# A change to a kernel

A Trainium2 kernel in Tile for eight cores. Each change is traced through the code before it is run; then its result is given, and at the end why.

## The inputs

From the reference program:

~~~python
kernel_name = 'mk_adaln_d1_jaxref_r8_7e01bd'
~~~

The reference program's inputs, by name, type and shape, before any split over the cores:

~~~text
L0_attn_x: bfloat16 [16, 256, 256]
L0_attn_w_qkv: bfloat16 [768, 256]
L0_attn_b_qkv: bfloat16 [768]
L0_attn_w_o: bfloat16 [256, 256]
L0_attn_b_o: bfloat16 [256]
L0_ffn_router_w: bfloat16 [8, 256]
L0_ffn_gate_w: bfloat16 [8, 512, 256]
L0_ffn_up_w: bfloat16 [8, 512, 256]
L0_ffn_down_w: bfloat16 [8, 256, 512]
L0_c: bfloat16 [16, 256]
L0_wmod: bfloat16 [256, 1536]
~~~

## The kernel

This version passes the check below.

~~~python
from concourse import mybir
from concourse.masks import make_identity, make_upper_triangular
BF = mybir.dt.bfloat16
F32 = mybir.dt.float32
I32 = mybir.dt.int32
ACT = mybir.ActivationFunctionType
ALU = mybir.AluOpType
X = mybir.AxisListType.X
P = 128
E = 8
EULER = 2.718281828459045
def input_shard_spec():
    rows = ("core_a", "core_b", "hbm")
    return {"L0_attn_x": (rows, None, None), "L0_c": (rows, None)}
def kernel(tc, ins, outs):
    nc = tc.nc
    V, S, G, T, SY = nc.vector, nc.scalar, nc.gpsimd, nc.tensor, nc.sync
    x, c = ins["L0_attn_x"], ins["L0_c"]
    wqkv, bqkv = ins["L0_attn_w_qkv"], ins["L0_attn_b_qkv"]
    wo, bo = ins["L0_attn_w_o"], ins["L0_attn_b_o"]
    rw, gw, uw, dw = (ins["L0_ffn_router_w"], ins["L0_ffn_gate_w"], ins["L0_ffn_up_w"], ins["L0_ffn_down_w"])
    wmod = ins["L0_wmod"]
    out = outs[0]
    with (
        tc.sbuf_pool(name="const", bufs=1) as cp,
        tc.sbuf_pool(name="work", bufs=2) as wp,
        tc.psum_pool(name="ps", bufs=2) as pp,
    ):
        def ps(tag, dt=F32):
            return pp.tile([P, 512 if dt == F32 else 1024], dt, name=f"ps{tag}" + ("" if dt == F32 else "h"), tag=tag, bufs=4 if tag == "A" else 2)
        x_sb = cp.tile([P, 4, 256], BF, name="x_sb")
        xv = x[:, :, :].rearrange("b (n p) d -> p (b n) d", p=P)
        SY.dma_start(out=x_sb[:, 0:2, :], in_=xv[:, 0:2, :])
        cT = cp.tile([P, 2, 2], BF, name="cT")
        for b in range(2):
            S.dma_start(out=cT[:, :, b], in_=c[b, :].rearrange("(k p) -> p k", p=P), allow_slow_non_contiguous=True)
        wT = cp.tile([P, 2, 768], BF, name="wT")
        SY.dma_start_transpose(out=wT[:], in_=wqkv[:, :])
        wm = [cp.tile([P, 2, 512], BF, name=f"wm{i}") for i in range(3)]
        wmv = wmod[:, :].rearrange("(k p) m -> p k m", p=P)
        S.dma_start(out=wm[0][:], in_=wmv[:, :, 0:512])
        S.dma_start(out=x_sb[:, 2:4, :], in_=xv[:, 2:4, :])
        qkb = cp.tile([P, 2, 4], F32, name="qkb")
        qkb0 = cp.tile([P, 2, 4], BF, name="qkb0")
        V.memset(qkb0[:], 0.0)
        bqk = bqkv[0:512].rearrange("(w t j r) -> j r w t", w=2, t=4, j=4)
        for j in range(4):
            G.dma_start(out=qkb0[32 * j : 32 * j + 16, :, :], in_=bqk[j], allow_slow_non_contiguous=True)
        wo_n = cp.tile([P, 2, 256], BF, name="wo_n")
        S.dma_start(out=wo_n[:], in_=wo[:, :].rearrange("(k p) d -> p k d", p=P))
        for i in range(1, 3):
            S.dma_start(out=wm[i][:], in_=wmv[:, :, 512 * i : 512 * i + 512])
        bo_c = cp.tile([P, 2], BF, name="bo_c")
        S.dma_start(out=bo_c[:], in_=bo[:].rearrange("(k p) -> p k", p=P), allow_slow_non_contiguous=True)
        bv_bc = cp.tile([P, 256], BF, name="bv_bc")
        S.dma_start(out=bv_bc[:], in_=bqkv[512:768].unsqueeze(0).to_broadcast([P, 256]))
        rw_n = cp.tile([8, 256], BF, name="rw_n")
        S.dma_start(out=rw_n[:], in_=rw[:, :])
        gT, uT, dT = [], [], []
        for e in range(E):
            for lst, nm, src, shp in ((gT, "g", gw, [P, 2, 512]), (uT, "u", uw, [P, 2, 512]), (dT, "d", dw, [P, 4, 256])):
                t = cp.tile(shp, BF, name=f"{nm}T{e}")
                SY.dma_start_transpose(out=t[:], in_=src[e])
                lst.append(t)
        wqk = cp.tile([P, 2, 2, 16, 32], BF, name="wqk")
        V.memset(wqk[:], 0.0)
        ident = cp.tile([P, P], BF, name="ident")
        make_identity(nc, ident[:])
        identf = cp.tile([P, P], F32, name="identf")
        V.tensor_copy(identf[:], ident[:])
        upper = cp.tile([P, P], BF, name="upper")
        make_upper_triangular(nc, upper[:])
        onesq = cp.tile([P, P], BF, name="onesq")
        V.memset(onesq[:], 1.0)
        io32 = cp.tile([P, P], I32, name="io32")
        G.iota(io32[:], [[1, P]], base=1, channel_multiplier=0)
        iota1 = cp.tile([P, P], BF, name="iota1")
        V.tensor_copy(iota1[:], io32[:])
        tri = cp.tile([P, 8, 8], F32, name="tri")
        V.memset(tri[:], 0.0)
        for e in range(1, 8):
            V.memset(tri[:, e, 0:e], 1.0)
        mhalf = cp.tile([P, 2], F32, name="mhalf")
        V.memset(mhalf[:], -0.5)
        eul = cp.tile([P, 16], F32, name="eul")
        V.memset(eul[:], EULER)
        vp = [cp.tile([P, 2, 16, 17], BF, name=f"vp{b}") for b in range(2)]
        for b in range(2):
            V.memset(vp[b][:, :, :, 16:17], 1.0)
        one16 = cp.tile([P, 1], F32, name="one16")
        V.tensor_reduce(one16[:], ident[:, 16:P:32], X, ALU.add)
        V.tensor_copy(qkb[:, 0], qkb0[:, 0])
        V.tensor_scalar(qkb[:, 1], qkb0[:, 1], one16[:], None, ALU.add)
        scf = cp.tile([P, 2, 2], F32, name="scf")
        sch = cp.tile([P, 2, 2], BF, name="sch")
        scl = cp.tile([P, 2, 2], BF, name="scl")
        S.activation(scf[:], cT[:], ACT.Silu)
        S.preload_act_table(ACT.Exp)
        V.tensor_copy(sch[:], scf[:])
        V.tensor_tensor(scl[:], scf[:], sch[:], ALU.subtract)
        parts = [(k, s) for k in range(2) for s in (sch, scl)]
        mods = []
        for i in range(3):
            pm = ps("C")
            for m in range(4):
                for n, (k, sc) in enumerate(parts):
                    T.matmul(pm[:, 2 * m : 2 * m + 2], lhsT=wm[i][:, k, 128 * m : 128 * m + 128], rhs=sc[:, k, :], start=n == 0, stop=n == 3)
            md = cp.tile([P, 2, 2, 2], F32, name=f"mod{i}")
            V.tensor_copy(md[:], pm[:, 0:8].rearrange("p (w k b) -> p w k b", w=2, k=2))
            mods.append(md)
        sa, ca, ga_r, sb, cb, gb_r = (mods[i][:, j] for i in range(3) for j in range(2))
        c1 = cp.tile([P, 2, 2, 2], F32, name="c1")
        V.tensor_scalar(c1[:, 0], ca, 1.0, None, ALU.add)
        V.tensor_scalar(c1[:, 1], cb, 1.0, None, ALU.add)
        sh = (sa, sb)
        gab = cp.tile([P, 2, 2, 2], F32, name="gab")
        gaa = cp.tile([P, 2, 2, 2], F32, name="gaa")
        gas = cp.tile([P, 2, 2, 2], F32, name="gas")
        for i, src in enumerate((ga_r, gb_r)):
            V.scalar_tensor_tensor(gaa[:, i], src, -1.0, src, ALU.mult, ALU.max)
            V.tensor_scalar(gas[:, i], src, 0.0, 2.0, ALU.is_ge, ALU.mult)
        V.tensor_scalar(gaa[:], gaa[:], 0.25, None, ALU.max)
        V.scalar_tensor_tensor(gab[:], gas[:], -1.0, gaa[:], ALU.add, ALU.mult)
        ga = gab[:, 0]
        rgc = cp.tile([P, 2, 2], F32, name="rgc")
        V.reciprocal(rgc[:], gab[:, 1])
        gb = cp.tile([P, 2, 256], F32, name="gb")
        rgb = cp.tile([P, 2, 256], F32, name="rgb")
        for dst, src in ((gb, gab[:, 1]), (rgb, rgc[:])):
            pg = ps("A")
            for b in range(2):
                for k in range(2):
                    o = 256 * b + 128 * k
                    T.matmul(pg[:, o : o + 128], lhsT=src[:, k, b : b + 1].to_broadcast([P, P]), rhs=identf[:], start=True, stop=True)
            S.copy(dst[:], pg[:].rearrange("p (b d) -> p b d", b=2))
        for w in range(2):
            for k in range(2):
                V.tensor_copy(wqk[:, w, k, :, 0:16], wT[:, k, 256 * w : 256 * w + 256].rearrange("p (h r) -> p h r", r=16))
        bo1 = cp.tile([P, 2, 256], F32, name="bo1")
        bos = cp.tile([P, 2], F32, name="bos")
        V.tensor_tensor(bo1[:], wo_n[:], bv_bc[:].unsqueeze(1).to_broadcast([P, 2, 256]), ALU.mult)
        V.tensor_reduce(bos[:], bo1[:], X, ALU.add)
        V.tensor_tensor(bos[:], bos[:], bo_c[:], ALU.add)
        bog = cp.tile([P, 2, 2], BF, name="bog")
        V.tensor_tensor(bog[:], ga, bos[:].unsqueeze(2).to_broadcast([P, 2, 2]), ALU.mult)
        woT = []
        for b in range(2):
            wog = wp.tile([P, 2, 256], BF, name="wog")
            for k in range(2):
                V.tensor_scalar(wog[:, k, :], wo_n[:, k, :], ga[:, k, b : b + 1], None, ALU.mult)
            w_ = cp.tile([P, 2, 256], BF, name=f"woT{b}")
            pt = ps("C", BF)
            for t in range(2):
                for k in range(2):
                    T.transpose(pt[:, 256 * t + 128 * k : 256 * t + 128 * k + 128], wog[:, k, 128 * t : 128 * t + 128], ident[:])
            S.copy(w_[:], pt[:, 0:512].rearrange("p (t e) -> p t e", t=2))
            woT.append(w_)
        rT = cp.tile([P, 2, 8], BF, name="rT")
        pr = ps("C", BF)
        for k in range(2):
            T.transpose(pr[:, 8 * k : 8 * k + 8], rw_n[:, 128 * k : 128 * k + 128], ident[0:8, 0:8])
        V.tensor_copy(rT[:], pr[:, 0:16].rearrange("p (k e) -> p k e", k=2))
        def layernorm(b, src, nm):
            st = wp.tile([P, 2, 6], F32, name="st")
            mv = wp.tile([P, 2, 2], F32, name="mv")
            rs = wp.tile([P, 2], F32, name="rs")
            hn = cp.tile([P, 2, 256], BF, name=f"hn{nm}{b}")
            for i in range(2):
                V.bn_stats(st[:, i, :], src[:, i, :])
                V.bn_aggr(mv[:, i, :], st[:, i, :])
            V.tensor_scalar(rs[:], mv[:, :, 1], 1e-5, None, ALU.add)
            G.tensor_tensor(rs[:], rs[:], mhalf[:], ALU.pow)
            for i in range(2):
                V.tensor_scalar(hn[:, i, :], src[:, i, :], mv[:, i, 0:1], rs[:, i : i + 1], ALU.subtract, ALU.mult)
            return hn
        def modulate(dst, src, which, k, b, eng):
            if eng == "act":
                S.activation(dst, src, ACT.Identity, bias=sh[which][:, k, b : b + 1], scale=c1[:, which, k, b : b + 1])
            else:
                V.tensor_scalar(dst, src, c1[:, which, k, b : b + 1], sh[which][:, k, b : b + 1], ALU.mult, ALU.add)
        def transpose_mod(b, hn, which, nm):
            pt = ps("C", BF)
            for k in range(2):
                for i in range(2):
                    T.transpose(pt[:, 256 * k + 128 * i : 256 * k + 128 * i + 128], hn[:, i, 128 * k : 128 * k + 128], ident[:])
            hT = cp.tile([P, 2, 256], BF, name=f"hT{nm}{b}")
            for k in range(2):
                modulate(hT[:, k, :], pt[:, 256 * k : 256 * k + 256], which, k, b, "act" if k == 0 else "dve")
            return hT
        def qkv(b, hT):
            q, k_ = (cp.tile([P, 4, 256], BF, name=f"qk{w}{b}") for w in range(2))
            for hf in range(2):
                for w, o in enumerate((q, k_)):
                    pq = ps("A")
                    for n in range(2):
                        t = 2 * hf + n
                        for k in range(2):
                            T.matmul(pq[:, 256 * n : 256 * n + 256], lhsT=wqk[:, w, k, 4 * t : 4 * t + 4, :], rhs=hT[:, k, :], start=k == 0, stop=k == 1)
                    if w == 0 or b == 1:
                        V.tensor_tensor(o[:, 2 * hf : 2 * hf + 2, :], pq[:].rearrange("p (t q) -> p t q", t=2), qkb[:, w, 2 * hf : 2 * hf + 2].unsqueeze(2).to_broadcast([P, 2, 256]), ALU.add)
                    else:
                        for n in range(2):
                            t = 2 * hf + n
                            S.activation(o[:, t, :], pq[:, 256 * n : 256 * n + 256], ACT.Identity, bias=qkb[:, w, t : t + 1])
            pv = ps("C")
            for i in range(2):
                for k in range(2):
                    T.matmul(pv[:, 256 * i : 256 * i + 256], lhsT=hT[:, k, 128 * i : 128 * i + 128], rhs=wT[:, k, 512:768], start=k == 0, stop=k == 1)
            V.tensor_copy(vp[b][:, :, :, 0:16], pv[:].rearrange("p (i h r) -> p i h r", i=2, r=16))
            return q, k_
        def attention(b, q, k_):
            pts = []
            for h in range(16):
                t, r = h // 4, slice(32 * (h % 4), 32 * (h % 4) + 32)
                sc = ps("A")
                for kt in range(2):
                    T.matmul(sc[:, 256 * kt : 256 * kt + 256], lhsT=k_[r, t, 128 * kt : 128 * kt + 128], rhs=q[r, t, :], start=True, stop=True)
                pT = cp.tile([P, 2, 256], BF, name=f"pT{h}", tag=f"pT{h}", bufs=2)
                S.activation(pT[:], sc[:].rearrange("p (k q) -> p k q", k=2), ACT.Exp, scale=0.25)
                pts.append(pT)
            o_n = cp.tile([P, 2, 16, 16], BF, name=f"on{b}")
            rc = cp.tile([P, 2, 16], F32, name=f"rc{b}")
            for i in range(2):
                po = ps("B")
                pov = po[:, 0:272].rearrange("p (h r) -> p h r", r=17)
                for h in range(16):
                    for kt in range(2):
                        T.matmul(pov[:, h, :], lhsT=pts[h][:, kt, 128 * i : 128 * i + 128], rhs=vp[b][:, kt, h, :], start=kt == 0, stop=kt == 1)
                V.reciprocal(rc[:, i, :], pov[:, :, 16])
                V.tensor_tensor(o_n[:, i], pov[:, :, 0:16], rc[:, i, :].unsqueeze(2).to_broadcast([P, 16, 16]), ALU.mult)
            return o_n, rc
        def attn_out(b, o_n):
            pt = ps("C", BF)
            for k in range(2):
                for i in range(2):
                    T.transpose(pt[:, 256 * k + 128 * i : 256 * k + 128 * i + 128], o_n[:, i, 8 * k : 8 * k + 8, :], ident[:])
            oT = cp.tile([P, 2, 256], BF, name=f"oT{b}")
            V.tensor_copy(oT[:], pt[:, 0:512].rearrange("p (k q) -> p k q", k=2))
            po = ps("C")
            for i in range(2):
                for k in range(2):
                    T.matmul(po[:, 256 * i : 256 * i + 256], lhsT=oT[:, k, 128 * i : 128 * i + 128], rhs=woT[b][:, k, :], start=k == 0, stop=False, skip_group_check=True)
                for k in range(2):
                    o = 256 * i + 128 * k
                    T.matmul(po[:, o : o + 128], lhsT=bog[:, k, b : b + 1].to_broadcast([P, P]), rhs=ident[:], start=False, stop=k == 1, skip_group_check=True)
            x1 = cp.tile([P, 2, 256], F32, name=f"x1{b}")
            V.tensor_tensor(x1[:], po[:].rearrange("p (i d) -> p i d", i=2), x_sb[:, 2 * b : 2 * b + 2, :], ALU.add)
            return x1
        def router(b, h2T):
            pl = ps("C")
            for i in range(2):
                for k in range(2):
                    T.matmul(pl[:, 8 * i : 8 * i + 8], lhsT=h2T[:, k, 128 * i : 128 * i + 128], rhs=rT[:, k, :], start=k == 0, stop=k == 1)
            lg = pl[:, 0:16].rearrange("p (i e) -> p i e", i=2)
            mx = wp.tile([P, 2], F32, name="mx")
            pe = wp.tile([P, 2, 8], F32, name="pe")
            z = wp.tile([P, 2], F32, name="z")
            z9 = wp.tile([P, 2], F32, name="z9")
            a = wp.tile([P, 2, 8, 8], F32, name="cmpa")
            q = wp.tile([P, 2, 8, 8], F32, name="cmpq")
            sx = wp.tile([P, 2, 8], F32, name="sx")
            mask = cp.tile([P, 2, 8], BF, name=f"mask{b}")
            w = cp.tile([P, 2, 8], F32, name=f"w{b}")
            V.tensor_reduce(mx[:], lg, X, ALU.max)
            V.tensor_tensor(pe[:], lg, mx[:].unsqueeze(2).to_broadcast([P, 2, 8]), ALU.subtract)
            G.tensor_tensor(pe[:].rearrange("p i e -> p (i e)"), eul[:], pe[:].rearrange("p i e -> p (i e)"), ALU.pow)
            pj = pe[:].unsqueeze(2).to_broadcast([P, 2, 8, 8])
            pi = pe[:].unsqueeze(3).to_broadcast([P, 2, 8, 8])
            V.tensor_tensor(q[:], pj, pi, ALU.is_equal)
            V.tensor_tensor(a[:], pj, pi, ALU.is_gt)
            V.tensor_tensor(q[:], q[:], tri[:].unsqueeze(1).to_broadcast([P, 2, 8, 8]), ALU.mult)
            V.tensor_reduce(z[:], pe[:], X, ALU.add)
            V.tensor_tensor(a[:], a[:], q[:], ALU.add)
            V.tensor_scalar(z9[:], z[:], 0.9, None, ALU.mult)
            V.tensor_tensor(a[:], a[:], pj, ALU.mult)
            V.reciprocal(z[:], z[:])
            V.tensor_reduce(sx[:], a[:], X, ALU.add)
            V.tensor_tensor(mask[:], sx[:], z9[:].unsqueeze(2).to_broadcast([P, 2, 8]), ALU.is_le)
            V.tensor_tensor(w[:], pe[:], z[:].unsqueeze(2).to_broadcast([P, 2, 8]), ALU.mult)
            V.tensor_tensor(w[:], w[:], mask[:], ALU.mult)
            return w, mask
        def dispatch(b, hn, w, mask):
            pc = ps("C")
            T.matmul(pc[:, 0:16], lhsT=upper[:], rhs=mask[:].rearrange("p i e -> p (i e)"), start=True, stop=False, skip_group_check=True)
            T.matmul(pc[:, 8:16], lhsT=onesq[:], rhs=mask[:, 0, :], start=False, stop=True, skip_group_check=True)
            pos = cp.tile([P, 2, 8], F32, name=f"pos{b}")
            V.tensor_tensor(pos[:], pc[:, 0:16].rearrange("p (i e) -> p i e", i=2), mask[:], ALU.mult)
            sel = cp.tile([P, 2, E, P], BF, name=f"sel{b}")
            hg = cp.tile([P, 2, E, P], BF, name=f"hg{b}")
            for e in range(E):
                for i in range(2):
                    V.tensor_scalar(sel[:, i, e, :], iota1[:], pos[:, i, e : e + 1], None, ALU.is_equal)
                if e % 4 == 3:
                    for k in range(2):
                        pg = ps("A")
                        for i in range(2):
                            T.matmul(pg[:], lhsT=hn[:, i, 128 * k : 128 * k + 128], rhs=sel[:, i, e - 3 : e + 1, :], start=i == 0, stop=i == 1)
                        modulate(hg[:, k, e - 3 : e + 1, :], pg[:].rearrange("p (e s) -> p e s", e=4), 1, k, b, "act" if k == 0 else "dve")
            whl = cp.tile([P, 2, 2, 8], BF, name=f"whl{b}")
            V.tensor_copy(whl[:, :, 0, :], w[:])
            V.tensor_tensor(whl[:, :, 1, :], w[:], whl[:, :, 0, :], ALU.subtract)
            pw = ps("C")
            for e in range(E):
                n = 0
                for i in range(2):
                    for hl in range(2):
                        T.matmul(pw[:, e : e + 1], lhsT=sel[:, i, e, :], rhs=whl[:, i, hl, e : e + 1], start=n == 0, stop=n == 3)
                        n += 1
            ws = cp.tile([P, E], F32, name=f"ws{b}")
            V.tensor_copy(ws[:], pw[:, 0:E])
            selT = cp.tile([P, E, 2, P], BF, name=f"selT{b}")
            for e2 in range(2):
                pt = ps("C", BF)
                for n in range(8):
                    e, i = 4 * e2 + n // 2, n % 2
                    T.transpose(pt[:, 128 * n : 128 * n + 128], sel[:, i, e, :], ident[:])
                V.tensor_copy(selT[:, 4 * e2 : 4 * e2 + 4], pt[:].rearrange("p (e i q) -> p e i q", e=4, i=2))
            return hg, ws, selT
        mine = cp.tile([P, 4, 256], BF, name="mine")
        def ffn(b, hg, ws, selT, x1):
            xg = cp.tile([P, 2, 256], F32, name=f"xg{b}")
            V.tensor_tensor(xg[:], x1[:], rgb[:, b, :].unsqueeze(1).to_broadcast([P, 2, 256]), ALU.mult)
            acc = ps("C")
            T.matmul(acc[:], lhsT=identf[:], rhs=xg[:].rearrange("p i d -> p (i d)"), start=True, stop=False, skip_group_check=True)
            for e in range(E):
                pgu = []
                for wt in (gT[e], uT[e]):
                    pg = ps("A")
                    for m in range(4):
                        for k in range(2):
                            T.matmul(pg[:, 128 * m : 128 * m + 128], lhsT=wt[:, k, 128 * m : 128 * m + 128], rhs=hg[:, k, e, :], start=k == 0, stop=k == 1)
                    pgu.append(pg)
                sg = wp.tile([P, 512], BF, name="sg", bufs=3)
                hh = wp.tile([P, 512], BF, name="hh", bufs=3)
                S.activation(sg[:], pgu[0][:], ACT.Silu)
                V.tensor_tensor(hh[:], sg[:], pgu[1][:], ALU.mult)
                po = ps("B")
                for m in range(4):
                    T.matmul(po[:, 0:256], lhsT=hh[:, 128 * m : 128 * m + 128], rhs=dT[e][:, m, :], start=m == 0, stop=m == 3)
                y = wp.tile([P, 256], BF, name="y", bufs=3)
                S.activation(y[:], po[:, 0:256], ACT.Identity, scale=ws[:, e : e + 1])
                for i in range(2):
                    T.matmul(acc[:, 256 * i : 256 * i + 256], lhsT=selT[:, e, i, :], rhs=y[:], start=False, stop=e == E - 1 and i == 1, skip_group_check=True)
            V.tensor_tensor(mine[:, 2 * b : 2 * b + 2, :], acc[:].rearrange("p (i d) -> p i d", i=2), gb[:, b, :].unsqueeze(1).to_broadcast([P, 2, 256]), ALU.mult)
        hT = []
        for b in range(2):
            hn = layernorm(b, x_sb[:, 2 * b : 2 * b + 2, :], "a")
            hT.append(transpose_mod(b, hn, 0, "a"))
        qk = [qkv(b, hT[b]) for b in range(2)]
        st = []
        for b in range(2):
            o_n, rc = attention(b, *qk[b])
            x1 = attn_out(b, o_n)
            hn = layernorm(b, x1, "f")
            h2T = transpose_mod(b, hn, 1, "f")
            w, mask = router(b, h2T)
            st.append((*dispatch(b, hn, w, mask), x1))
        for b in range(2):
            ffn(b, *st[b])
        every = cp.tile([P, 8, 1024], BF, name="every")
        with tc.collective(replica_groups=[list(range(8))], shared_outs=[every[:]], sems=1) as cc:
            (recv,) = cc.sems
            inc = cc.remote_dma_broadcast_einops(every[:], mine[:].rearrange("p n d -> p (n d)"), remote_sem=recv, repeat="R p f -> S p R f")
            cc.wait_inc(recv, inc, acquire=[every[:]])
        ov = out[:, :, :].rearrange("(r b) (n p) d -> p r (b n) d", r=8, p=P)
        for r in range(8):
            (SY if r % 2 == 0 else S).dma_start(out=ov[:, r], in_=every[:, r, :].rearrange("p (n d) -> p n d", n=4))
~~~

## The check

Each version is built for the chip and then run in the instruction-level simulator with its race detector on. The run must end, and the outputs must be finite and agree with the reference within bounds. A version can fail by a data race, a semaphore race, a deadlock, NaN or inf, wrong values, a read of memory that it has not written, or a refusal by the build. The simulator fills memory that was never written with NaN and refuses most reads of bytes that still belong to an earlier tile. Tile gives a tile its slot at its first write; tiles of one tag take their slots in the order in which the code first writes them, while other ready work may be reordered; a deadlock over slots is found when the kernel is built.

## Change 1, to the kernel above

~~~diff
--- before.py
+++ after.py
@@ -8,7 +8,6 @@
 X = mybir.AxisListType.X
 P = 128
 E = 8
-EULER = 2.718281828459045
 def input_shard_spec():
     rows = ("core_a", "core_b", "hbm")
     return {"L0_attn_x": (rows, None, None), "L0_c": (rows, None)}
@@ -27,7 +26,7 @@
         tc.psum_pool(name="ps", bufs=2) as pp,
     ):
         def ps(tag, dt=F32):
-            return pp.tile([P, 512 if dt == F32 else 1024], dt, name=f"ps{tag}" + ("" if dt == F32 else "h"), tag=tag, bufs=4 if tag == "A" else 2)
+            return pp.tile([P, 512 if dt == F32 else 1024], dt, name=f"ps{tag}" + ("" if dt == F32 else "h"), tag=tag, bufs={"A": 3, "B": 2, "C": 2, "D": 1}[tag])
         x_sb = cp.tile([P, 4, 256], BF, name="x_sb")
         xv = x[:, :, :].rearrange("b (n p) d -> p (b n) d", p=P)
         SY.dma_start(out=x_sb[:, 0:2, :], in_=xv[:, 0:2, :])
@@ -79,11 +78,9 @@
         tri = cp.tile([P, 8, 8], F32, name="tri")
         V.memset(tri[:], 0.0)
         for e in range(1, 8):
-            V.memset(tri[:, e, 0:e], 1.0)
+            V.memset(tri[:, e, 0:e], 1e-30)
         mhalf = cp.tile([P, 2], F32, name="mhalf")
         V.memset(mhalf[:], -0.5)
-        eul = cp.tile([P, 16], F32, name="eul")
-        V.memset(eul[:], EULER)
         vp = [cp.tile([P, 2, 16, 17], BF, name=f"vp{b}") for b in range(2)]
         for b in range(2):
             V.memset(vp[b][:, :, :, 16:17], 1.0)
@@ -124,15 +121,6 @@
         ga = gab[:, 0]
         rgc = cp.tile([P, 2, 2], F32, name="rgc")
         V.reciprocal(rgc[:], gab[:, 1])
-        gb = cp.tile([P, 2, 256], F32, name="gb")
-        rgb = cp.tile([P, 2, 256], F32, name="rgb")
-        for dst, src in ((gb, gab[:, 1]), (rgb, rgc[:])):
-            pg = ps("A")
-            for b in range(2):
-                for k in range(2):
-                    o = 256 * b + 128 * k
-                    T.matmul(pg[:, o : o + 128], lhsT=src[:, k, b : b + 1].to_broadcast([P, P]), rhs=identf[:], start=True, stop=True)
-            S.copy(dst[:], pg[:].rearrange("p (b d) -> p b d", b=2))
         for w in range(2):
             for k in range(2):
                 V.tensor_copy(wqk[:, w, k, :, 0:16], wT[:, k, 256 * w : 256 * w + 256].rearrange("p (h r) -> p h r", r=16))
@@ -160,145 +148,178 @@
         for k in range(2):
             T.transpose(pr[:, 8 * k : 8 * k + 8], rw_n[:, 128 * k : 128 * k + 128], ident[0:8, 0:8])
         V.tensor_copy(rT[:], pr[:, 0:16].rearrange("p (k e) -> p k e", k=2))
-        def layernorm(b, src, nm):
+        def rstd(mv, n, nm):
+            rs = wp.tile([P, n], F32, name=f"rs{nm}")
+            V.tensor_scalar(rs[:], mv[:, :, 1], 1e-5, None, ALU.add)
+            G.tensor_tensor(rs[:], rs[:], mhalf[:, 0:n], ALU.pow)
+            return rs
+        hT = cp.tile([P, 2, 2, 256], BF, name="hT")
+        def layer1(b):
             st = wp.tile([P, 2, 6], F32, name="st")
             mv = wp.tile([P, 2, 2], F32, name="mv")
-            rs = wp.tile([P, 2], F32, name="rs")
-            hn = cp.tile([P, 2, 256], BF, name=f"hn{nm}{b}")
-            for i in range(2):
-                V.bn_stats(st[:, i, :], src[:, i, :])
+            hn = wp.tile([P, 2, 256], BF, name="hn1")
+            for i in range(2):
+                V.bn_stats(st[:, i, :], x_sb[:, 2 * b + i, :])
                 V.bn_aggr(mv[:, i, :], st[:, i, :])
-            V.tensor_scalar(rs[:], mv[:, :, 1], 1e-5, None, ALU.add)
-            G.tensor_tensor(rs[:], rs[:], mhalf[:], ALU.pow)
-            for i in range(2):
-                V.tensor_scalar(hn[:, i, :], src[:, i, :], mv[:, i, 0:1], rs[:, i : i + 1], ALU.subtract, ALU.mult)
-            return hn
-        def modulate(dst, src, which, k, b, eng):
-            if eng == "act":
-                S.activation(dst, src, ACT.Identity, bias=sh[which][:, k, b : b + 1], scale=c1[:, which, k, b : b + 1])
-            else:
-                V.tensor_scalar(dst, src, c1[:, which, k, b : b + 1], sh[which][:, k, b : b + 1], ALU.mult, ALU.add)
-        def transpose_mod(b, hn, which, nm):
+            rs = rstd(mv, 2, "a")
+            for i in range(2):
+                V.tensor_scalar(hn[:, i, :], x_sb[:, 2 * b + i, :], mv[:, i, 0:1], rs[:, i : i + 1], ALU.subtract, ALU.mult)
             pt = ps("C", BF)
             for k in range(2):
                 for i in range(2):
                     T.transpose(pt[:, 256 * k + 128 * i : 256 * k + 128 * i + 128], hn[:, i, 128 * k : 128 * k + 128], ident[:])
-            hT = cp.tile([P, 2, 256], BF, name=f"hT{nm}{b}")
             for k in range(2):
-                modulate(hT[:, k, :], pt[:, 256 * k : 256 * k + 256], which, k, b, "act" if k == 0 else "dve")
-            return hT
-        def qkv(b, hT):
-            q, k_ = (cp.tile([P, 4, 256], BF, name=f"qk{w}{b}") for w in range(2))
-            for hf in range(2):
-                for w, o in enumerate((q, k_)):
-                    pq = ps("A")
-                    for n in range(2):
-                        t = 2 * hf + n
-                        for k in range(2):
-                            T.matmul(pq[:, 256 * n : 256 * n + 256], lhsT=wqk[:, w, k, 4 * t : 4 * t + 4, :], rhs=hT[:, k, :], start=k == 0, stop=k == 1)
-                    if w == 0 or b == 1:
-                        V.tensor_tensor(o[:, 2 * hf : 2 * hf + 2, :], pq[:].rearrange("p (t q) -> p t q", t=2), qkb[:, w, 2 * hf : 2 * hf + 2].unsqueeze(2).to_broadcast([P, 2, 256]), ALU.add)
-                    else:
-                        for n in range(2):
-                            t = 2 * hf + n
-                            S.activation(o[:, t, :], pq[:, 256 * n : 256 * n + 256], ACT.Identity, bias=qkb[:, w, t : t + 1])
+                src = pt[:, 256 * k : 256 * k + 256]
+                if k == 0:
+                    S.activation(hT[:, k, b, :], src, ACT.Identity, bias=sa[:, k, b : b + 1], scale=c1[:, 0, k, b : b + 1])
+                else:
+                    V.tensor_scalar(hT[:, k, b, :], src, c1[:, 0, k, b : b + 1], sa[:, k, b : b + 1], ALU.mult, ALU.add)
+        qT, kT = (cp.tile([P, 4, 2, 256], BF, name=f"qk{w}") for w in range(2))
+        def proj_qk(t):
+            for w, o in enumerate((qT, kT)):
+                pq = ps("C")
+                for k in range(2):
+                    T.matmul(pq[:], lhsT=wqk[:, w, k, 4 * t : 4 * t + 4, :], rhs=hT[:, k, :, :], start=k == 0, stop=k == 1)
+                dst, src = o[:, t], pq[:].rearrange("p (b q) -> p b q", b=2)
+                if w == 0 or t > 1:
+                    V.tensor_scalar(dst, src, qkb[:, w, t : t + 1], None, ALU.add)
+                else:
+                    S.activation(dst, src, ACT.Identity, bias=qkb[:, w, t : t + 1])
+        def proj_v(b):
             pv = ps("C")
             for i in range(2):
                 for k in range(2):
-                    T.matmul(pv[:, 256 * i : 256 * i + 256], lhsT=hT[:, k, 128 * i : 128 * i + 128], rhs=wT[:, k, 512:768], start=k == 0, stop=k == 1)
+                    T.matmul(pv[:, 256 * i : 256 * i + 256], lhsT=hT[:, k, b, 128 * i : 128 * i + 128], rhs=wT[:, k, 512:768], start=k == 0, stop=k == 1)
             V.tensor_copy(vp[b][:, :, :, 0:16], pv[:].rearrange("p (i h r) -> p i h r", i=2, r=16))
-            return q, k_
-        def attention(b, q, k_):
+        class Group:
+            pass
+        def attend(G_, q):
+            g = G_.g
+            po = [ps("B") for b in range(2)]
             pts = []
+            def weigh(h):
+                for b in range(2):
+                    for kt in range(2):
+                        T.matmul(po[b][:, 17 * h : 17 * h + 17], lhsT=pts[h][:, b, kt, :], rhs=vp[b][:, kt, h, :], start=kt == 0, stop=kt == 1, skip_group_check=True)
             for h in range(16):
                 t, r = h // 4, slice(32 * (h % 4), 32 * (h % 4) + 32)
                 sc = ps("A")
-                for kt in range(2):
-                    T.matmul(sc[:, 256 * kt : 256 * kt + 256], lhsT=k_[r, t, 128 * kt : 128 * kt + 128], rhs=q[r, t, :], start=True, stop=True)
-                pT = cp.tile([P, 2, 256], BF, name=f"pT{h}", tag=f"pT{h}", bufs=2)
-                S.activation(pT[:], sc[:].rearrange("p (k q) -> p k q", k=2), ACT.Exp, scale=0.25)
+                for b in range(2):
+                    for kt in range(2):
+                        T.matmul(sc[:, 256 * b + 128 * kt : 256 * b + 128 * kt + 128], lhsT=kT[r, t, b, 128 * kt : 128 * kt + 128], rhs=q[r, t, b, 128 * g : 128 * g + 128], start=True, stop=True)
+                pT = wp.tile([P, 2, 2, P], BF, name="pT", tag=f"pT{h}", bufs=2)
+                S.activation(pT[:], sc[:].rearrange("p (b k q) -> p b k q", b=2, k=2), ACT.Exp, scale=0.25)
                 pts.append(pT)
-            o_n = cp.tile([P, 2, 16, 16], BF, name=f"on{b}")
-            rc = cp.tile([P, 2, 16], F32, name=f"rc{b}")
-            for i in range(2):
-                po = ps("B")
-                pov = po[:, 0:272].rearrange("p (h r) -> p h r", r=17)
-                for h in range(16):
-                    for kt in range(2):
-                        T.matmul(pov[:, h, :], lhsT=pts[h][:, kt, 128 * i : 128 * i + 128], rhs=vp[b][:, kt, h, :], start=kt == 0, stop=kt == 1)
-                V.reciprocal(rc[:, i, :], pov[:, :, 16])
-                V.tensor_tensor(o_n[:, i], pov[:, :, 0:16], rc[:, i, :].unsqueeze(2).to_broadcast([P, 16, 16]), ALU.mult)
-            return o_n, rc
-        def attn_out(b, o_n):
+                if h >= 3:
+                    weigh(h - 3)
+                yield
+            for h in range(13, 16):
+                weigh(h)
+            G_.o = wp.tile([P, 2, 16, 16], BF, name="on")
+            G_.rc = cp.tile([P, 2, 16], F32, name=f"rc{g}")
+            for b in range(2):
+                pov = po[b][:, 0:272].rearrange("p (h r) -> p h r", r=17)
+                V.reciprocal(G_.rc[:, b, :], pov[:, :, 16])
+                V.tensor_tensor(G_.o[:, b], pov[:, :, 0:16], G_.rc[:, b, :].unsqueeze(2).to_broadcast([P, 16, 16]), ALU.mult)
+        def chain(G_):
+            g = G_.g
             pt = ps("C", BF)
-            for k in range(2):
-                for i in range(2):
-                    T.transpose(pt[:, 256 * k + 128 * i : 256 * k + 128 * i + 128], o_n[:, i, 8 * k : 8 * k + 8, :], ident[:])
-            oT = cp.tile([P, 2, 256], BF, name=f"oT{b}")
+            for i in range(2):
+                for k in range(2):
+                    T.transpose(pt[:, 256 * k + 128 * i : 256 * k + 128 * i + 128], G_.o[:, i, 8 * k : 8 * k + 8, :], ident[:])
+            oT = wp.tile([P, 2, 256], BF, name="oT")
             V.tensor_copy(oT[:], pt[:, 0:512].rearrange("p (k q) -> p k q", k=2))
+            yield
             po = ps("C")
             for i in range(2):
-                for k in range(2):
-                    T.matmul(po[:, 256 * i : 256 * i + 256], lhsT=oT[:, k, 128 * i : 128 * i + 128], rhs=woT[b][:, k, :], start=k == 0, stop=False, skip_group_check=True)
+                T.matmul(po[:, 256 * i : 256 * i + 256], lhsT=ident[:], rhs=x_sb[:, 2 * i + g, :], start=True, stop=False, skip_group_check=True)
                 for k in range(2):
                     o = 256 * i + 128 * k
-                    T.matmul(po[:, o : o + 128], lhsT=bog[:, k, b : b + 1].to_broadcast([P, P]), rhs=ident[:], start=False, stop=k == 1, skip_group_check=True)
-            x1 = cp.tile([P, 2, 256], F32, name=f"x1{b}")
-            V.tensor_tensor(x1[:], po[:].rearrange("p (i d) -> p i d", i=2), x_sb[:, 2 * b : 2 * b + 2, :], ALU.add)
-            return x1
-        def router(b, h2T):
+                    T.matmul(po[:, o : o + 128], lhsT=bog[:, k, i : i + 1].to_broadcast([P, P]), rhs=ident[:], start=False, stop=False, skip_group_check=True)
+                for k in range(2):
+                    T.matmul(po[:, 256 * i : 256 * i + 256], lhsT=oT[:, k, 128 * i : 128 * i + 128], rhs=woT[i][:, k, :], start=False, stop=k == 1, skip_group_check=True)
+            x1 = po[:].rearrange("p (i d) -> p i d", i=2)
+            yield
+            st = wp.tile([P, 2, 6], F32, name="st")
+            mv = wp.tile([P, 2, 2], F32, name="mv")
+            for i in range(2):
+                V.bn_stats(st[:, i, :], x1[:, i, :])
+                V.bn_aggr(mv[:, i, :], st[:, i, :])
+            rs = rstd(mv, 2, "f")
+            yield
+            hc = wp.tile([P, 2, 256], F32, name="hc")
+            G_.h2 = cp.tile([P, 2, 256], BF, name=f"h2{g}", bufs=1)
+            for i in range(2):
+                V.scalar_tensor_tensor(hc[:, i, :], x1[:, i, :], mv[:, i, 0:1], c1b[:, i, :], ALU.subtract, ALU.mult)
+            for i in range(2):
+                V.scalar_tensor_tensor(G_.h2[:, i, :], hc[:, i, :], rs[:, i : i + 1], sbb[:, i, :], ALU.mult, ALU.add)
+            yield
+            pt = ps("C", BF)
+            for i in range(2):
+                for k in range(2):
+                    T.transpose(pt[:, 256 * k + 128 * i : 256 * k + 128 * i + 128], G_.h2[:, i, 128 * k : 128 * k + 128], ident[:])
+            h2T = wp.tile([P, 2, 256], BF, name="h2T")
+            V.tensor_copy(h2T[:], pt[:, 0:512].rearrange("p (k q) -> p k q", k=2))
+            G_.xg = cp.tile([P, 2, 256], F32, name=f"xg{g}")
+            V.tensor_tensor(G_.xg[:], x1, rgb[:], ALU.mult)
             pl = ps("C")
             for i in range(2):
                 for k in range(2):
                     T.matmul(pl[:, 8 * i : 8 * i + 8], lhsT=h2T[:, k, 128 * i : 128 * i + 128], rhs=rT[:, k, :], start=k == 0, stop=k == 1)
+            yield
             lg = pl[:, 0:16].rearrange("p (i e) -> p i e", i=2)
             mx = wp.tile([P, 2], F32, name="mx")
             pe = wp.tile([P, 2, 8], F32, name="pe")
             z = wp.tile([P, 2], F32, name="z")
             z9 = wp.tile([P, 2], F32, name="z9")
-            a = wp.tile([P, 2, 8, 8], F32, name="cmpa")
             q = wp.tile([P, 2, 8, 8], F32, name="cmpq")
             sx = wp.tile([P, 2, 8], F32, name="sx")
-            mask = cp.tile([P, 2, 8], BF, name=f"mask{b}")
-            w = cp.tile([P, 2, 8], F32, name=f"w{b}")
+            G_.mask = cp.tile([P, 2, 8], BF, name=f"mask{g}")
+            G_.w = cp.tile([P, 2, 8], F32, name=f"w{g}")
             V.tensor_reduce(mx[:], lg, X, ALU.max)
             V.tensor_tensor(pe[:], lg, mx[:].unsqueeze(2).to_broadcast([P, 2, 8]), ALU.subtract)
-            G.tensor_tensor(pe[:].rearrange("p i e -> p (i e)"), eul[:], pe[:].rearrange("p i e -> p (i e)"), ALU.pow)
+            S.activation(pe[:], pe[:], ACT.Exp)
             pj = pe[:].unsqueeze(2).to_broadcast([P, 2, 8, 8])
             pi = pe[:].unsqueeze(3).to_broadcast([P, 2, 8, 8])
-            V.tensor_tensor(q[:], pj, pi, ALU.is_equal)
-            V.tensor_tensor(a[:], pj, pi, ALU.is_gt)
-            V.tensor_tensor(q[:], q[:], tri[:].unsqueeze(1).to_broadcast([P, 2, 8, 8]), ALU.mult)
+            V.tensor_tensor(q[:], pj, pi, ALU.subtract)
+            V.tensor_tensor(q[:], q[:], tri[:].unsqueeze(1).to_broadcast([P, 2, 8, 8]), ALU.add)
+            for i in range(2):
+                V.scalar_tensor_tensor(q[:, i], q[:, i], 0.0, pj[:, i], ALU.is_gt, ALU.mult)
+            V.tensor_reduce(sx[:], q[:], X, ALU.add)
             V.tensor_reduce(z[:], pe[:], X, ALU.add)
-            V.tensor_tensor(a[:], a[:], q[:], ALU.add)
             V.tensor_scalar(z9[:], z[:], 0.9, None, ALU.mult)
-            V.tensor_tensor(a[:], a[:], pj, ALU.mult)
+            V.tensor_tensor(G_.mask[:], sx[:], z9[:].unsqueeze(2).to_broadcast([P, 2, 8]), ALU.is_le)
+            yield
+            pc = ps("C")
+            T.matmul(pc[:, 0:16], lhsT=upper[:], rhs=G_.mask[:].rearrange("p i e -> p (i e)"), start=True, stop=False, skip_group_check=True)
+            T.matmul(pc[:, 8:16], lhsT=onesq[:], rhs=G_.mask[:, 0, :], start=False, stop=True, skip_group_check=True)
+            G_.pos = cp.tile([P, 2, 8], F32, name=f"pos{g}")
+            V.tensor_tensor(G_.pos[:], pc[:, 0:16].rearrange("p (i e) -> p i e", i=2), G_.mask[:], ALU.mult)
             V.reciprocal(z[:], z[:])
-            V.tensor_reduce(sx[:], a[:], X, ALU.add)
-            V.tensor_tensor(mask[:], sx[:], z9[:].unsqueeze(2).to_broadcast([P, 2, 8]), ALU.is_le)
-            V.tensor_tensor(w[:], pe[:], z[:].unsqueeze(2).to_broadcast([P, 2, 8]), ALU.mult)
-            V.tensor_tensor(w[:], w[:], mask[:], ALU.mult)
-            return w, mask
-        def dispatch(b, hn, w, mask):
-            pc = ps("C")
-            T.matmul(pc[:, 0:16], lhsT=upper[:], rhs=mask[:].rearrange("p i e -> p (i e)"), start=True, stop=False, skip_group_check=True)
-            T.matmul(pc[:, 8:16], lhsT=onesq[:], rhs=mask[:, 0, :], start=False, stop=True, skip_group_check=True)
-            pos = cp.tile([P, 2, 8], F32, name=f"pos{b}")
-            V.tensor_tensor(pos[:], pc[:, 0:16].rearrange("p (i e) -> p i e", i=2), mask[:], ALU.mult)
-            sel = cp.tile([P, 2, E, P], BF, name=f"sel{b}")
-            hg = cp.tile([P, 2, E, P], BF, name=f"hg{b}")
+            V.tensor_tensor(G_.w[:], pe[:], z[:].unsqueeze(2).to_broadcast([P, 2, 8]), ALU.mult)
+            V.tensor_tensor(G_.w[:], G_.w[:], G_.mask[:], ALU.mult)
+            yield
+        def dispatch(G_):
+            g = G_.g
+            sel = wp.tile([P, 2, E, P], BF, name="sel")
+            G_.hg = cp.tile([P, 2, E, P], BF, name=f"hg{g}")
             for e in range(E):
                 for i in range(2):
-                    V.tensor_scalar(sel[:, i, e, :], iota1[:], pos[:, i, e : e + 1], None, ALU.is_equal)
+                    V.tensor_scalar(sel[:, i, e, :], iota1[:], G_.pos[:, i, e : e + 1], None, ALU.is_equal)
                 if e % 4 == 3:
                     for k in range(2):
                         pg = ps("A")
                         for i in range(2):
-                            T.matmul(pg[:], lhsT=hn[:, i, 128 * k : 128 * k + 128], rhs=sel[:, i, e - 3 : e + 1, :], start=i == 0, stop=i == 1)
-                        modulate(hg[:, k, e - 3 : e + 1, :], pg[:].rearrange("p (e s) -> p e s", e=4), 1, k, b, "act" if k == 0 else "dve")
-            whl = cp.tile([P, 2, 2, 8], BF, name=f"whl{b}")
-            V.tensor_copy(whl[:, :, 0, :], w[:])
-            V.tensor_tensor(whl[:, :, 1, :], w[:], whl[:, :, 0, :], ALU.subtract)
+                            T.matmul(pg[:], lhsT=G_.h2[:, i, 128 * k : 128 * k + 128], rhs=sel[:, i, e - 3 : e + 1, :], start=i == 0, stop=i == 1)
+                        dst, src = G_.hg[:, k, e - 3 : e + 1, :], pg[:].rearrange("p (e s) -> p e s", e=4)
+                        if k == 0:
+                            S.copy(dst, src)
+                        else:
+                            V.tensor_copy(dst, src)
+                    yield
+            whl = wp.tile([P, 2, 2, 8], BF, name="whl")
+            V.tensor_copy(whl[:, :, 0, :], G_.w[:])
+            V.tensor_tensor(whl[:, :, 1, :], G_.w[:], whl[:, :, 0, :], ALU.subtract)
             pw = ps("C")
             for e in range(E):
                 n = 0
@@ -306,62 +327,99 @@
                     for hl in range(2):
                         T.matmul(pw[:, e : e + 1], lhsT=sel[:, i, e, :], rhs=whl[:, i, hl, e : e + 1], start=n == 0, stop=n == 3)
                         n += 1
-            ws = cp.tile([P, E], F32, name=f"ws{b}")
-            V.tensor_copy(ws[:], pw[:, 0:E])
-            selT = cp.tile([P, E, 2, P], BF, name=f"selT{b}")
+            G_.ws = cp.tile([P, E], F32, name=f"ws{g}")
+            V.tensor_copy(G_.ws[:], pw[:, 0:E])
+            yield
+            G_.selT = cp.tile([P, E, 2, P], BF, name=f"selT{g}")
             for e2 in range(2):
                 pt = ps("C", BF)
                 for n in range(8):
                     e, i = 4 * e2 + n // 2, n % 2
                     T.transpose(pt[:, 128 * n : 128 * n + 128], sel[:, i, e, :], ident[:])
-                V.tensor_copy(selT[:, 4 * e2 : 4 * e2 + 4], pt[:].rearrange("p (e i q) -> p e i q", e=4, i=2))
-            return hg, ws, selT
-        mine = cp.tile([P, 4, 256], BF, name="mine")
-        def ffn(b, hg, ws, selT, x1):
-            xg = cp.tile([P, 2, 256], F32, name=f"xg{b}")
-            V.tensor_tensor(xg[:], x1[:], rgb[:, b, :].unsqueeze(1).to_broadcast([P, 2, 256]), ALU.mult)
-            acc = ps("C")
-            T.matmul(acc[:], lhsT=identf[:], rhs=xg[:].rearrange("p i d -> p (i d)"), start=True, stop=False, skip_group_check=True)
-            for e in range(E):
+                V.tensor_copy(G_.selT[:, 4 * e2 : 4 * e2 + 4], pt[:].rearrange("p (e i q) -> p e i q", e=4, i=2))
+                yield
+        def ffn(G_):
+            acc = ps("D")
+            T.matmul(acc[:], lhsT=identf[:], rhs=G_.xg[:].rearrange("p i d -> p (i d)"), start=True, stop=False, skip_group_check=True)
+            hs = [None] * E
+            def up(e):
                 pgu = []
                 for wt in (gT[e], uT[e]):
                     pg = ps("A")
                     for m in range(4):
                         for k in range(2):
-                            T.matmul(pg[:, 128 * m : 128 * m + 128], lhsT=wt[:, k, 128 * m : 128 * m + 128], rhs=hg[:, k, e, :], start=k == 0, stop=k == 1)
+                            T.matmul(pg[:, 128 * m : 128 * m + 128], lhsT=wt[:, k, 128 * m : 128 * m + 128], rhs=G_.hg[:, k, e, :], start=k == 0, stop=k == 1)
                     pgu.append(pg)
                 sg = wp.tile([P, 512], BF, name="sg", bufs=3)
-                hh = wp.tile([P, 512], BF, name="hh", bufs=3)
+                hs[e] = wp.tile([P, 512], BF, name="hh", bufs=3)
                 S.activation(sg[:], pgu[0][:], ACT.Silu)
-                V.tensor_tensor(hh[:], sg[:], pgu[1][:], ALU.mult)
+                V.tensor_tensor(hs[e][:], sg[:], pgu[1][:], ALU.mult)
+            def down(e):
                 po = ps("B")
                 for m in range(4):
-                    T.matmul(po[:, 0:256], lhsT=hh[:, 128 * m : 128 * m + 128], rhs=dT[e][:, m, :], start=m == 0, stop=m == 3)
+                    T.matmul(po[:, 0:256], lhsT=hs[e][:, 128 * m : 128 * m + 128], rhs=dT[e][:, m, :], start=m == 0, stop=m == 3)
                 y = wp.tile([P, 256], BF, name="y", bufs=3)
-                S.activation(y[:], po[:, 0:256], ACT.Identity, scale=ws[:, e : e + 1])
+                S.activation(y[:], po[:, 0:256], ACT.Identity, scale=G_.ws[:, e : e + 1])
                 for i in range(2):
-                    T.matmul(acc[:, 256 * i : 256 * i + 256], lhsT=selT[:, e, i, :], rhs=y[:], start=False, stop=e == E - 1 and i == 1, skip_group_check=True)
-            V.tensor_tensor(mine[:, 2 * b : 2 * b + 2, :], acc[:].rearrange("p (i d) -> p i d", i=2), gb[:, b, :].unsqueeze(1).to_broadcast([P, 2, 256]), ALU.mult)
-        hT = []
+                    T.matmul(acc[:, 256 * i : 256 * i + 256], lhsT=G_.selT[:, e, i, :], rhs=y[:], start=False, stop=e == E - 1 and i == 1, skip_group_check=True)
+            for e in range(E):
+                up(e)
+                if e >= 1:
+                    down(e - 1)
+                yield
+            down(E - 1)
+            G_.out = cp.tile([P, 2, 256], BF, name=f"mine{G_.g}")
+            V.tensor_tensor(G_.out[:], acc[:].rearrange("p (i d) -> p i d", i=2), gbb[:], ALU.mult)
+        def run(*gens):
+            live = list(gens)
+            while live:
+                for it in list(live):
+                    if next(it, live) is live:
+                        live.remove(it)
+        def seq(*gens):
+            for it in gens:
+                yield from it
+        groups = [Group(), Group()]
+        for g, G_ in enumerate(groups):
+            G_.g = g
         for b in range(2):
-            hn = layernorm(b, x_sb[:, 2 * b : 2 * b + 2, :], "a")
-            hT.append(transpose_mod(b, hn, 0, "a"))
-        qk = [qkv(b, hT[b]) for b in range(2)]
-        st = []
-        for b in range(2):
-            o_n, rc = attention(b, *qk[b])
-            x1 = attn_out(b, o_n)
-            hn = layernorm(b, x1, "f")
-            h2T = transpose_mod(b, hn, 1, "f")
-            w, mask = router(b, h2T)
-            st.append((*dispatch(b, hn, w, mask), x1))
-        for b in range(2):
-            ffn(b, *st[b])
-        every = cp.tile([P, 8, 1024], BF, name="every")
-        with tc.collective(replica_groups=[list(range(8))], shared_outs=[every[:]], sems=1) as cc:
-            (recv,) = cc.sems
-            inc = cc.remote_dma_broadcast_einops(every[:], mine[:].rearrange("p n d -> p (n d)"), remote_sem=recv, repeat="R p f -> S p R f")
-            cc.wait_inc(recv, inc, acquire=[every[:]])
-        ov = out[:, :, :].rearrange("(r b) (n p) d -> p r (b n) d", r=8, p=P)
-        for r in range(8):
-            (SY if r % 2 == 0 else S).dma_start(out=ov[:, r], in_=every[:, r, :].rearrange("p (n d) -> p n d", n=4))
+            layer1(b)
+        def setup():
+            proj_qk(0)
+            yield
+            proj_qk(1)
+            yield
+            yield
+            proj_v(0)
+            yield
+            proj_v(1)
+            yield
+            proj_qk(2)
+            yield
+            yield
+            proj_qk(3)
+            yield
+        run(setup(), attend(groups[0], qT))
+        rows_of = {}
+        for nm, src in (("c1b", c1[:, 1]), ("sbb", sb), ("rgb", rgc[:]), ("gbb", gab[:, 1])):
+            dst = cp.tile([P, 2, 256], F32, name=nm)
+            pg = ps("C")
+            for b in range(2):
+                for k in range(2):
+                    o = 256 * b + 128 * k
+                    T.matmul(pg[:, o : o + 128], lhsT=src[:, k, b : b + 1].to_broadcast([P, P]), rhs=identf[:], start=True, stop=True)
+            V.tensor_copy(dst[:], pg[:].rearrange("p (b d) -> p b d", b=2))
+            rows_of[nm] = dst
+        c1b, sbb, rgb, gbb = (rows_of[nm] for nm in ("c1b", "sbb", "rgb", "gbb"))
+        run(seq(chain(groups[0]), dispatch(groups[0])), attend(groups[1], qT))
+        run(seq(chain(groups[1]), dispatch(groups[1])), ffn(groups[0]))
+        run(ffn(groups[1]))
+        ov = out[:, :, :].rearrange("(r b) (g p) d -> g p r b d", r=8, p=P)
+        for g, G_ in enumerate(groups):
+            every = cp.tile([P, 8, 512], BF, name=f"every{g}")
+            with tc.collective(replica_groups=[list(range(8))], shared_outs=[every[:]], sems=1) as cc:
+                (recv,) = cc.sems
+                inc = cc.remote_dma_broadcast_einops(every[:], G_.out[:].rearrange("p n d -> p (n d)"), remote_sem=recv, repeat="R p f -> S p R f")
+                cc.wait_inc(recv, inc, acquire=[every[:]])
+            for r in range(8):
+                (SY if r % 2 == 0 else S).dma_start(out=ov[g, :, r], in_=every[:, r, :].rearrange("p (n d) -> p n d", n=2))
~~~

### Trace

1. The hunks, in order.
   - `EULER` and `eul` go.
   - `ps` gives tag A 3 slots, B 2, C 2 and a new D 1.
   - `tri` holds 1e-30 instead of 1.0.
   - The early `gb`/`rgb` loop goes; `c1b`, `sbb`, `rgb`, `gbb` are made later through tag C.
   - `layernorm`, `modulate`, `qkv` and `attention` become `layer1`, `proj_qk`, `proj_v`, and the generators `attend`, `chain`, `dispatch`, `ffn`.
   - Groups now split the query rows, each holding both batches. `hT`, `qT`, `kT` hold both batches.
   - `run` interleaves the generators; `setup` feeds the projections to `attend(groups[0], qT)`.
   - The output uses two `every` tiles and two collectives.

2. PSUM space: 3 + 2 + 2 + 1 = 8 tiles, each 512 × 4 = 1024 × 2 = 2048 bytes. The Trainium skill's PSUM page gives 8 banks of 2 KiB per partition, so this fills PSUM exactly and closes.

3. Names. Does anything still read `eul`, `gb` or the early `rgb`? The router uses `S.activation(pe[:], pe[:], ACT.Exp)`. `chain` reads `c1b`, `sbb`, `rgb` and `ffn` reads `gbb`; these are closure names, assigned by `c1b, sbb, rgb, gbb = (...)` before the first `run(seq(chain(...` executes a body. The names close.

4. Operands.
   - `proj_qk` has rhs `hT[:, k, :, :]`, 2 × 256 = 512 columns, one bank.
   - `V.scalar_tensor_tensor(hc..., x1[:, i, :], ..., c1b...)` takes one tensor from PSUM and one from SBUF.
   - `G.tensor_tensor(rs, rs, mhalf[:, 0:n], pow)` has SBUF operands only.
   - `T.matmul(po, lhsT=ident, rhs=x_sb[...])` is bf16 on both sides.
   No illegal operand appears.

5. Accumulation in `chain`'s `po`. Per half i the first matmul is `ident` × `x_sb` with `start=True` over 256 columns, then the two `bog` products and the two `oT` products with `start=False`. Half 1's start clears the bank's bits when half 0 is already complete, so half 0's data stays.
   In `attend`, `po[b]` gets one two-matmul group per head (kt = 0 starts, kt = 1 stops) before the next head starts in that bank. Both patterns close.

6. Slots of tag C in `chain`. The first `pt` takes one slot and `po` the other, which `x1` keeps. The second `pt` waits for the `oT` copy, traced earlier. `pl` can take the slot freed by the `h2T` copy, the second `pt`'s last reader, which stands before `pl`'s matmuls. `pc` can take the slot freed by `po`'s last reader, `V.tensor_tensor(G_.xg[:], x1, rgb[:], ...)`. In runs 2 and 3 the partner generator uses only A, B or D, so C shows no cycle.
   Tag B: `attend` holds both slots through a run, and no other user of B shares runs 1 or 2. In run 3 only `ffn(groups[0])` uses B.
   Tag A: `up(e)` needs two of three and `dispatch` one; each reader follows at once. No deadlock found.

7. The interleaving, by hand. `run` calls `next(it, live)` on `setup()` first, then on `attend`, once each per round.
   - Round 1: `proj_qk(0)`, first yield. `attend`: `po` tiles made, h = 0, scores from t = 0, `pts[0]`, yield.
   - Round 2: `proj_qk(1)`, second yield. `attend`: h = 1.
   - Round 3: the bare third `yield`. `attend`: h = 2, `if h >= 3` false.
   - Round 4: `proj_v(0)`, fourth yield. `attend`: h = 3, so `weigh(h - 3)` = `weigh(0)`.
   - Round 5: `proj_v(1)`, fifth yield. `attend`: h = 4, `weigh(1)`.
   Is q/k ready? t = 1 is first needed at h = 4 in round 5 and was written in round 2. `proj_qk(2)` comes in round 6 and is needed at h = 8 in round 9. `proj_qk(3)` follows after one bare yield, in round 8, and is needed at h = 12 in round 13. That side closes.

8. Is `vp` ready? `weigh(0)` in round 4 runs `for b in range(2)` with `rhs=vp[b][:, kt, h, :]`, 17 columns. For b = 0, `proj_v(0)` has just been traced in the same round, so columns 0:16 are written.
   For b = 1 the only earlier writer of `vp[1]` is `V.memset(vp[b][:, :, :, 16:17], 1.0)`, which covers column 16. Columns 0:16 of `vp[1]` are written by `V.tensor_copy(vp[b][:, :, :, 0:16], ...)` inside `proj_v(1)`, which is traced only in round 5.
   So the matmuls `po[1][:, 0:17]` for head 0, kt = 0 and 1, read 16 unwritten columns on all 128 partitions.

9. Can reordering by Tile rescue this? Dependencies follow the order of the code. The later copy in `proj_v(1)` is a write after that read, so it is held behind `weigh(0)`, never ahead. No line before round 4 fills `vp[1][..., 0:16]`; the tile is in `cp` with one slot and its own name, so the bytes are fresh.
   Heads 1 to 15 of group 0 and all heads of group 1 read `vp[1]` after round 5 and are sound. The head-0 product in batch 1, group 0 is not: unwritten bytes hold NaN in the simulator.

10. Remaining places.
   - `tri`: equal pairs give 0 + 1e-30 > 0 for lower indices and 0 otherwise, so tie handling holds.
   - `G_.out` is [P, 2, 256], so its flattened 512 columns match `every` at [P, 8, 512]. `ov[g, :, r]` is [P, 2, 256] and matches.
   - Two collectives each take their own `cc.sems`; how semaphores are recycled between them is not printed.
   - The SBUF growth is small.

11. Weighing. The premature read of `vp[1]` in round 4 occurs on every schedule, on every core, early in attention. The read itself comes first. The unprinted collective details come far later. The forecast is a read of memory never written.

Verdict before the run: it reads memory that it has not written, or goes out of bounds (chance of passing: 4 in 100).

### Result

The version read memory that it had not written, or went out of bounds.

~~~text
concourse.bass_interp.WorkerFailure: Worker process crashed during simulation: 1 (exit code 1), 2 (exit code 1), 3 (exit code 1), 4 (exit code 1), 5 (exit code 1), 6 (exit code 1), 7 (exit code 1), 8 (exit code 1)
Worker 1 raised RuntimeError: Attempt to read data for sbuf tensor vp1_212 (id: 52) accessed memory that's partially uninitialized
(The other workers' errors are in this exception's `raised`, and on stderr.)
~~~

## Trying a fix

Step 8 found this fault. The `vp1_212` of worker 1's message is `vp[1]`; "partially uninitialized" fits the written column 16 beside the unwritten columns 0:16 that `weigh(0)` reads in round 4, before `proj_v(1)` in round 5. All 8 workers exited with code 1.

~~~diff
--- before.py
+++ after.py
@@ -390,5 +390,4 @@
             proj_qk(1)
             yield
-            yield
             proj_v(0)
             yield
~~~

Without the bare yield, `proj_v(0)` falls in round 3 and `proj_v(1)` in round 4, ahead of `weigh(0)`. `proj_qk(2)` and `proj_qk(3)` move to rounds 5 and 7, needed in 9 and 13. No tile is added; PSUM stays at 8 banks. The later phases have not yet been reached: an expert chosen by more than 128 of a group's 256 tokens, or the two collectives, could hide a second fault. Chance of passing: 80 in 100.

The patched version passed the check.

The pass confirms that tracing `proj_v(1)` before `weigh(0)` removes the failure, and that no second fault shows under the check; it does not prove more than 128 tokens per expert harmless, and the patched version was not run on a chip. The patch cures the fault. It gives up one bare `yield`, so the later projections are traced one round earlier. By the code, weighing one head later in `attend` would also do (`h >= 4` with `weigh(h - 4)`, and the closing loop from head 12 so that no head is dropped); this was not run.

## Why change 1 failed

Tile takes dependencies in the order in which the code is traced: a read waits for the writes to its bytes traced before it and for no write traced after it, and a write to those bytes traced after it is held behind it. Before the change, `qk = [qkv(b, hT[b]) for b in range(2)]` filled `vp` for both batches before the first `attention` call. `run` gave up that order when it interleaved `setup` with `attend`.

A chip would be harmed too (not run): the code makes the copy a later write, so head 0 of batch 1 in the first group would use stale bytes.

The trace in hindsight. The forecast was right; step 8 decided it, with step 7's round count and step 9's remark that the copy is a write after the read. Step 9's "after round 5" is loose for head 1: `weigh(1)` reads `vp[1]` in round 5 itself, after the copy traced earlier in that round.

The failure settled none of the later run-time doubts. Step 10 left semaphore recycling between the two collectives to unprinted lines; the patched version, which differs only in `setup`, ran clean there in the simulator. It likewise built with the slot counts of step 6.

To carry over. When straight-line code is split into generators advanced in turn, list which call runs in each round and check that every producer is traced before its first consumer, for every batch the consumer loops over; a tile partly filled by a memset still has unwritten columns.
